# A change to a kernel

A Trainium2 kernel in raw Bass. Each change is traced through the code before it is run; then its result is given, and at the end why.

## The inputs

From the reference program:

~~~python
kernel_name = 'mk_decoder_preln_d1_seqx_r4_887ef1'
~~~

The reference program's inputs, by name, type and shape:

~~~text
x: float32 [8, 112, 512]
ctx_512: float32 [8, 375, 128]
L0_attn_Wq: float32 [512, 512]
L0_attn_Wk: float32 [128, 512]
L0_attn_Wv: float32 [128, 512]
L0_attn_Wp: float32 [512, 512]
L0_xattn_Wq: float32 [2048, 512]
L0_xattn_w_kc_q: float32 [16, 128, 384]
L0_xattn_w_kc_kv: float32 [16, 128, 128]
L0_xattn_W_qr: float32 [16, 384, 64]
L0_xattn_W_kr: float32 [16, 128, 64]
L0_xattn_Wo: float32 [512, 2048]
L0_ffn_gate: float32 [8, 512]
L0_ffn_expert_bias: float32 [8]
L0_ffn_w1: float32 [8, 256, 512]
L0_ffn_w2: float32 [8, 512, 256]
L0_ffn_w3: float32 [8, 256, 512]
L0_ffn_shared_w1: float32 [256, 512]
L0_ffn_shared_w2: float32 [512, 256]
L0_ffn_shared_w3: float32 [256, 512]
~~~

## The kernel

This version passes the check below. Parts that the changes do not touch are left out, as marked.

~~~python
from contextlib import ExitStack
from dataclasses import dataclass
import concourse.bass as bass
from concourse import mybir
F32 = mybir.dt.float32
F32R = mybir.dt.float32r
BF16 = mybir.dt.bfloat16
F16 = mybir.dt.float16
I32 = mybir.dt.int32
U32 = mybir.dt.uint32
ALU = mybir.AluOpType
ACT = mybir.ActivationFunctionType
X = mybir.AxisListType.X
B, T, C = 8, 112, 512
# ... lines 15 to 84 left out
class Route:
# ... lines 86 to 99 left out
    place: object
    slot: object
    slot_u: object
ROUTE_SHAPES = {
# ... lines 104 to 107 left out
    "spread": ([T, EXPERTS, EXPERTS], F32), "place": ([T, HALF, EXPERTS], F32), "slot": ([T, TOP2, HALF], F32),
# ... lines 109 to 139 left out
def locate(dve, own, r, below, prefix, ready):
    blocks_of(dve, own, r, below)
    own.link(dve.scalar_tensor_tensor(r.place[:, :, :], r.start[:, :].unsqueeze(1).broadcast_to([T, HALF, EXPERTS]), 128.0,
                                      prefix.rearrange("p (b e) -> p b e", b=HALF), ALU.mult, ALU.add))
    slots_of(dve, own, r, ready)
def slots_of(dve, own, r, ready):
    own.link(dve.tensor_tensor(r.work[:, :, :, :], r.chosen[:, :, :, :],
                               r.place[:, :, :].unsqueeze(1).broadcast_to([T, TOP2, HALF, EXPERTS]), ALU.mult))
# ... lines 148 to 206 left out
def attention(nc, a, sem, sb, ctx, ident, x_sb, xn2_hl, w_raw, p_raw, mask, stats_all, ow_dram, kvn_dram, kvt_dram, aw_dram,
# ... lines 208 to 219 left out
    PSCALE = 2.0 ** 15
# ... lines 221 to 235 left out
    ow = {p: tile(f"ow{p}", [128, 2, 2, C], F16) for p in (2, 3)}
# ... lines 237 to 251 left out
    routes("best", "which", "whichf", "n_i", "place", "slot")
# ... lines 253 to 281 left out
    ow.update((p, tile(f"ow{p}", [128, 2, 2, C], F16)) for p in (4, 5))
# ... lines 283 to 285 left out
    ow.update((p, tile(f"ow{p}", [128, 2, 2, C], F16)) for p in (6, 7))
# ... lines 287 to 299 left out
    ow_raw = [tile(f"ow_raw{z}", [128, 2, C]) for z in range(2)]
# ... lines 301 to 305 left out
    ow.update((p, tile(f"ow{p}", [128, 2, 2, C], F16)) for p in (0, 1))
# ... lines 307 to 313 left out
    scale, rest, orest = tile("scale", [128, B + 1]), tile("rest", [128, B + 1]), tile("orest", [128, B])
# ... lines 315 to 358 left out
    qw_high, qw_low, ow_scaled, ow_high, ow_low = sem("qw_high"), sem("qw_low"), sem("ow_scaled"), sem("ow_high"), sem("ow_low")
    ow_late = sem("ow_late")
    kv_loaded = [sem(f"kv_loaded{s}") for s in range(HALF)]
    filled, high_copied, emptied = sem("filled"), sem("high_copied"), sem("emptied")
    xs_done, xmax_done, xexp_done, xrec_done, xp_ready = (
        sem("xs_done"), sem("xmax_done"), sem("xexp_done"), sem("xrec_done"), sem("xp_ready"))
    xpv_done, xc_high, xc_low = sem("xpv_done"), sem("xc_high"), sem("xc_low")
    out_done, x_added = sem("xout_done"), sem("x_added")
    blank_ready = sem("blank_ready")
    xn0_ready, slot0_ready, aggregated = sem("xn0_ready"), sem("slot0_ready"), sem("aggregated")
    gate, bias, iota, tri, ones, below, token = (small[name] for name in ("gate", "bias", "iota", "tri", "ones", "below", "token"))
    FIRST_HALF = slice(0, HALF)
    sw_loaded, sd_loaded, sh_high, sh_low = sem("sw_loaded"), sem("sd_loaded"), sem("sh_high"), sem("sh_low")
    SHARED = ((sd_raw[:, 1], sd_hl[:, 0], sd_hl[:, 1]), (sw_raw[:, 1, 0], sw_hl[:, 0, 0], sw_hl[:, 1, 0]),
              (sw_raw[:, 1, 1], sw_hl[:, 0, 1], sw_hl[:, 1, 1]))
    FIRST = ("Q0", "Q1", "H0a", "H0b", "Q2", "H1a", "H1b", "Q3", "H2a", "H2b", "H3a", "H3b")
    STARTS = ("Q0", "A0", "Q1", "A1", "H0a", "H0b", "A2", "Q2", "H1a", "H1b", "Q3", "H2a", "H2b", "B0", "H3a", "H3b",
              "B1", "B2")
    LATER = ("A0", "A1", "A2", "B0", "B1", "B2")
    ROUTED = 2 * HALF
    INSIDE = {3: ("X6",), ROUTED + 3: ("T0",), ROUTED + 5: ("G1", "T2"), ROUTED + 6: ("G3",)}
    BEHIND = {3: ("X7",), ROUTED + 3: ("G0", "T1"), ROUTED + 5: ("G2", "T3"), STEPS: ("C",)}
    AT = {name: n for part in (INSIDE, BEHIND) for n, names in part.items() for name in names}
    def ring(n):
        if n == 0 or (n % HALF == 0 and n < STEPS):
            return FIRST if n == 0 else STARTS
        return LATER[0:4] + INSIDE.get(n, ()) + LATER[4:] + BEHIND.get(n, ())
    def qw_count(u, i):
# ... lines 387 to 399 stand in the diff
        return sum(len(ring(m)) for m in range(n)) + ring(n).index(name)
    def bank_of(n, name):
        return turn_ps[use(n, name) % 3]
    def turned_tiles(part):
        return range(ATILES) if part == "A" else range(ATILES, TILES)
    def turned_cols(part):
        return slice(0, ATILES * 128) if part == "A" else slice(ATILES * 128, OT)
    def width(part):
        return len(turned_tiles(part)) * 128
    def slot(n, k):
        return (TILES * n + k) % SLOTS
    def s_bank(n, k):
        return s_ps[:, (TILES * n + k) % 3, :]
    def batch(n):
        return HALF * (n // (HALF * OCTS)) + n % HALF
    with nc.Block() as block:
        @block.sync
        def _(sp):
            def load_m(p):
                sp.dma_start(raw_m[:, :], a["raw"][p, :, 0:R_KCQ + R_QR]).then_inc(raw_m_loaded, 16)
            def load_q(p):
                o = R_KCQ + R_QR
                sp.dma_start(raw_q[:, :], a["raw"][p, :, o:o + R_WQ]).then_inc(raw_q_loaded, 16)
            def load_b(p):
                o = R_KCQ + R_QR + R_WQ
                sp.dma_start(raw_b[:, :], a["raw"][p, :, o:o + R_KV + R_WO]).then_inc(raw_b_loaded, 16)
            def load_x(j):
                sp.dma_start(x_sb[:, 2 * j:2 * j + 2, :], a["x"][:, 2 * j:2 * j + 2, :]).then_inc(x_loaded[j], 16)
            def load_ctx(b):
                sp.dma_start(ctx_raw[b % 2][:, :, :], a["ctx"][:, b]).then_inc(ctx_loaded[b % 2], 16)
            def load_query_weights(u, i):
                p = 4 * (u % OCTS) + i
                sp.dma_start(qw_raw[:, i, 1, 0:C], aw_dram[p]).then_inc(qw_loaded[i], 16)
# ... lines 433 to 439 stand in the diff
                sp.dma_start(kvr[s][:, :], kvn_dram[HALF * half + s].rearrange("l c d -> l (c d)")).then_inc(kv_loaded[s], 16)
            load_x(0)
            sp.dma_start(ident[:, :], a["ident"]).then_inc(const_loaded, 16)
            for z in range(2):
                sp.dma_start(w_raw[:, 2 * z:2 * z + 2, :], a["wqkv"][:, 2 * z:2 * z + 2, :]).then_inc(wqkv_loaded[z], 16)
            sp.dma_start(qcos[:, :], a["qcos"]).then_inc(tab_loaded, 16)
            sp.dma_start(qsin[:, :], a["qsin"]).then_inc(tab_loaded, 16)
            load_x(1)
            sp.dma_start(mask[:, :, :], a["mask"]).then_inc(mask_loaded, 16)
            load_m(0)
            sp.dma_start(kcos[:, :, :], a["kcos"]).then_inc(rope_tab, 16)
            sp.dma_start(ksin[:, :, :], a["ksin"]).then_inc(rope_tab, 16)
            load_ctx(0)
            load_b(0)
            load_q(0)
            for j in range(2, ROUNDS):
                load_x(j)
            sp.dma_start(p_raw[:, :, :], a["wp"]).then_inc(wp_loaded, 16)
            load_ctx(1)
            for p in range(PAIRS):
                if p + 1 < PAIRS:
                    sp.wait_ge(mt_done, p + 1)
                    load_m(p + 1)
                sp.wait_ge(b_copied, 2 * p + 2)
                if p + 1 < PAIRS:
                    load_b(p + 1)
# ... lines 466 to 542 left out
        def _(pe):
# ... lines 544 to 723 left out
                    return
                tiles = turned_tiles(part)
                if c == 0:
                    pe.wait_ge(xp_ready, TILES * (n - 1) + tiles[-1] + 1)
                bank = x_take(n, f"{part}{c}")
                for j, k in enumerate(tiles):
                    mm = pe.transpose(bank[0:LP, j * 128:(j + 1) * 128], xprob[slot(n - 1, k)][:, c * LP:(c + 1) * LP],
                                      ident[:, :])
                mm.then_inc(filled, 1)
            def gather(n, q):
                if n == 0:
                    return
                wait(pe, xc_low, 2 * (n - 1) + q)
                if n == 1 and q == 0:
                    pe.wait_ge(x1_added, B)
                if q == 0:
                    pe.wait_ge(kvn_low, kvn_count(n - 1))
                kv = kvn[(n - 1) % HALF]
                tok = slice(q * HT, (q + 1) * HT)
                for c in range(LC):
                    pe.wait_ge(emptied, use(n, f"{'AB'[q]}{c}") + 1)
                    mm = mm3(pe, c_ps[:, 0:HT], (kv[:, 0, c * XD:(c + 1) * XD], kv[:, 1, c * XD:(c + 1) * XD]),
                             (pt_hl[:, c, 0, tok], pt_hl[:, c, 1, tok]), start=(c == 0), stop=(c == LC - 1))
                mm.then_inc(xpv_done, 1)
            def x_project(m, i):
                if m < 0:
# ... lines 750 to 762 stand in the diff
            def turn_tokens(b):
                n, name = AT[f"T{b}"], f"T{b}"
                pe.wait_ge(xn0_ready, 2 + b + 1)
                turn(x_take(n, name), xn0, filled)
            def turn_second(b):
                n, name = AT[f"X{b}"], f"X{b}"
                pe.wait_ge(xn0_ready, b - B + 3)
                turn(x_take(n, name), xn0, filled)
            def route_tokens(b):
                n, name = AT[f"G{b}"], f"G{b}"
                pe.wait_ge(high_copied, use(AT[f"T{b}"], f"T{b}") + 1)
                bank = x_take(n, name)
                if b == 0:
                    pe.wait_ge(rows_laid, 16 * 6)
                for k in range(KC):
                    mm = pe.matmul(bank[0:T, 0:EXPERTS], xt0[:, k, :], gate[:, k, :], start=(k == 0), stop=(k == KC - 1))
                mm.then_inc(filled, 1)
            def count_chosen():
                pe.wait_ge(both_ready, 1)
                count_rows(pe, x_take(AT["C"], "C"), route, tri, ones).then_inc(filled, 1)
            def route_part(names):
                for name in names:
                    if name == "C":
                        count_chosen()
                    elif name[0] == "X":
                        turn_second(int(name[1]))
# ... lines 789 to 819 left out
            def later_step(n):
# ... lines 821 to 832 left out
                route_part(INSIDE.get(n, ()))
# ... lines 834 to 840 left out
                route_part(BEHIND.get(n, ()))
# ... lines 842 to 960 left out
        def _(act):
# ... lines 962 to 975 left out
            def exp(i, q):
                act.wait_ge(s_shifted, 2 * i + q + 1)
                act.activation(prob[q][:, :, :, :], prob[q][:, :, :, :], ACT.Exp, scale=SCALE).then_inc(s_exp, 1)
# ... lines 979 to 1026 left out
                act.wait_ge(filled, use(n, name) + 1)
                act.copy(dst, src).then_inc(high_copied, 1)
            def pair_high(n, i):
                high(n, f"Q{i}", qr_hl[i % 2][:, 0, :], bank_of(n, f"Q{i}")[:, 0:HT])
            def x_heads_high(n, i):
                if n == 0 and i == 0:
                    act.wait_ge(a_stored, 16 * PAIRS)
                    act.wait_ge(b_stored, 16 * PAIRS)
                    act.wait_ge(kvt_stored, 16 * B)
                    for z in range(2):
                        act.wait_ge(kvn_stored[z], 16 * (B // 2))
                for j in range(2):
                    h, name = 2 * i + j, f"H{i}{'ab'[j]}"
                    high(n, name, qt_hl[:, 0, :, h * T:(h + 1) * T],
                         bank_of(n, name)[:, 0:HT].rearrange("p (s t) -> p s t", s=HALF))
            def x_probs_high(n, part, c):
                if n:
                    name = f"{part}{c}"
                    act.wait_ge(filled, use(n, name) + 1)
                    act.activation(pt_hl[:, c, 0, turned_cols(part)], bank_of(n, name)[0:LP, 0:width(part)], ACT.Copy,
                                   scale=PSCALE).then_inc(high_copied, 1)
            def x_context_high(n, q):
                if n:
                    act.wait_ge(xpv_done, 2 * (n - 1) + q + 1)
                    act.activation(ctx_hl[q][:, 0, :], c_ps[:, 0:HT], ACT.Copy, scale=1.0 / PSCALE).then_inc(xc_high, 1)
            def exps(n, k):
                z = slot(n, k)
# ... lines 1054 to 1065 stand in the diff
                    act.copy(ow[p][:, 0], ow_raw[p % 2][:, :, :]).then_inc(ow_high, 1)
                else:
                    act.wait_ge(ow_loaded[p % 2], 16 * (p // 2) + 16)
                    act.activation(ow[p][:, 0], ow_raw[p % 2][:, :, :], ACT.Copy, scale=scale[:, B:B + 1]).then_inc(ow_high, 1)
            def context_split_high(n):
                half, s, m = n // (HALF * OCTS), n % HALF, batch(n)
                if n % (HALF * OCTS) >= HALF:
                    return
                act.wait_ge(kv_loaded[s], 32 * half + 32)
                act.wait_ge(scaled, 1)
                if half:
                    act.wait_ge(xpv_done, 2 * (n - HALF + 1))
                act.activation(kvn[s][:, 0, :], kvr[s][:, :], ACT.Copy, scale=scale[0:LP, m:m + 1]).then_inc(kvn_high, 1)
            def shared_high(part):
                act.wait_ge(sw_loaded if part else sd_loaded, 16)
                act.copy(SHARED[part][1], SHARED[part][0]).then_inc(sh_high, 1)
            def tokens_high(b):
                name = f"T{b}"
                n = AT[name]
                act.wait_ge(filled, use(n, name) + 1)
                act.copy(xt0[:, :, :], cols(bank_of(n, name)))
                act.copy(x2_part(0, b), cols(bank_of(n, name))).then_inc(high_copied, 1)
            def second_high(b):
                name = f"X{b}"
                act.wait_ge(filled, use(AT[name], name) + 1)
                act.copy(x2_part(0, b), cols(bank_of(AT[name], name))).then_inc(high_copied, 1)
            def score_exp(b):
                name = f"G{b}"
                act.wait_ge(filled, use(AT[name], name) + 1)
                bank = bank_of(AT[name], name)
                act.activation(bank[0:T, EXPERTS:2 * EXPERTS], bank[0:T, 0:EXPERTS], ACT.Exp, scale=-1.0).then_inc(high_copied, 1)
            def lay_first_rows():
                act.wait_ge(both_ready, 2)
                for b in range(HALF):
                    for r in range(IN_ATTENTION[b]):
                        act.activation(rows_a[:, b, r, 0:C], x_sb[:, b, :], ACT.Identity, bias=kept["shift"][:, r, b:b + 1],
                                       scale=kept["weight"][:, r, b:b + 1]).then_inc(rows_ready, 1)
            def copy_counts():
                high(AT["C"], "C", counts0[:, :], bank_of(AT["C"], "C")[0:T, 0:(HALF + 1) * EXPERTS])
            def route_part(names):
                for name in names:
                    if name == "C":
                        copy_counts()
                    elif name[0] == "X":
                        second_high(int(name[1]))
                    elif name[0] == "T":
                        tokens_high(int(name[1]))
# ... lines 1113 to 1120 stand in the diff
                x_probs_high(n, "A", 2)
                context_split_high(n)
                pair_high(n, 2)
                x_heads_high(n, 1)
                exps(n, 0)
                x_context_high(n, 0)
                pair_high(n, 3)
                x_heads_high(n, 2)
                exps(n, 1)
# ... lines 1130 to 1138 stand in the diff
            def later_step(n):
                u, s = n // HALF, n % HALF
                x_probs_high(n, "A", 0)
                exps(n, 0)
                x_probs_high(n, "A", 1)
                exps(n, 1)
                x_probs_high(n, "A", 2)
                exps(n, 2)
                x_probs_high(n, "B", 0)
                exps(n, 3)
                if s >= 2:
                    x_query_weights_high(u + 1, 2 * (s - 2))
                exps(n, 4)
                x_context_high(n, 0)
# ... lines 1153 to 1160 stand in the diff
                if n == STEPS - 3:
                    shared_high(0)
                if n >= STEPS - 2:
                    shared_high(n - STEPS + 3)
                x_context_high(n, 1)
                route_part(BEHIND.get(n, ()))
            def last_step(n):
                for c in range(LC):
                    x_probs_high(n, "A", c)
                x_probs_high(n, "B", 0)
                x_context_high(n, 0)
                x_probs_high(n, "B", 1)
                x_probs_high(n, "B", 2)
                x_context_high(n, 1)
                route_part(BEHIND[n])
                lay_first_rows()
            for k in range(KC):
                if k % 2 == 0:
                    act.wait_ge(wqkv_loaded[k // 2], 16)
                act.copy(wqkv_hl[:, 0, k, :], w_raw[:, k, :]).then_inc(wqkv_high, 1)
                if k < 2:
                    x_high(0, k)
            copy_v(0, 0)
            for i in range(ROUNDS):
                more = i + 1 < ROUNDS
                p = 2 * i
# ... lines 1187 to 1227 left out
                copy_query_weight(p + 1)
                context_turned_high(p + 1)
                if i:
                    x2_part_high(i, 0)
                    x2_part_high(i, 1)
                copy_turned_query_weight(p + 1)
                if i == 0:
                    act.wait_ge(wp_loaded, 16)
                    act.copy(wp_hl[:, 0], p_raw[:, :, :]).then_inc(wp_high, 1)
                out_squares(p + 1)
                if more:
                    exp(i, 1)
            copy_probs(ROUNDS, 0)
            exp(ROUNDS - 1, 1)
            heads_high(ROUNDS, 0)
            pair_high(0, 1)
            x_heads_high(0, 0)
            pair_high(0, 2)
            copy_probs(ROUNDS, 1)
            x_heads_high(0, 1)
            heads_high(ROUNDS, 1)
            out_weights_high(0)
            exps(0, 0)
            pair_high(0, 3)
            out_weights_high(1)
            x_heads_high(0, 2)
            exps(0, 1)
            exps(0, 2)
            x_heads_high(0, 3)
            exps(0, 3)
            context_split_high(0)
            for k in range(4, TILES):
                exps(0, k)
            for n in range(1, STEPS):
                if n % HALF == 0:
                    start_step(n)
                else:
                    later_step(n)
            last_step(STEPS)
        @block.vector
        def _(dve):
            own = Chain(dve, dve_chain)
            def layernorm(b0, dst, ready):
                dve.wait_ge(x1_added, b0 + 2)
                for q in range(2):
                    dve.bn_stats(stats[:, q, :], x_sb[:, b0 + q, :]).then_inc(dve_chain, 1)
                own.n += 2
                dve.wait_ge(dve_chain, own.base + own.n)
                for q in range(2):
                    dve.bn_aggr(var[:, q, :], stats[:, q, :]).then_inc(dve_chain, 1)
                own.n += 2
                dve.wait_ge(dve_chain, own.base + own.n)
                own.link(dve.tensor_copy(vv[:, :], var[:, :, 1]))
                rsqrt(dve, own.link, vv[:, :], rstd[:, :], newt[:, :], rstd[:, :].bitcast(I32), vv[:, :].bitcast(I32))
                wait(dve, x2t_done, b0)
                for q in range(2):
                    dve.tensor_scalar(dst[q][:, :], x_sb[:, b0 + q, :], var[:, q, 0:1], rstd[:, q:q + 1],
                                      ALU.subtract, ALU.mult).then_inc(ready, 1)
# ... lines 1286 to 1293 left out
            def first_norm(i):
                wait(dve, xt_done, 2 * i)
                wait(dve, norm0_ready, min(i, 2))
                for q in range(2):
                    b = 2 * i + q
                    dve.tensor_scalar(xn[q][:, :], x_sb[:, b, :], mean1[:, b, 0:1], rstd1[:, b:b + 1],
                                      ALU.subtract, ALU.mult).then_inc(xn_ready, 1)
            def x_low(i, q):
                dve.wait_ge(xt_high, 2 * i + q + 1)
                dve.tensor_tensor(xt_hl[q][:, 1], cols(f_ps[q]), xt_hl[q][:, 0], ALU.subtract).then_inc(xt_low, 1)
# ... lines 1304 to 1321 left out
            def shift(i, q):
# ... lines 1323 to 1327 left out
                dve.tensor_tensor(prob[q][:, :, :, :], s4, top[:, :, :].unsqueeze(3).broadcast_to([T, PER, GROUPS, T]),
                                  ALU.subtract).then_inc(s_shifted, 1)
# ... lines 1330 to 1333 left out
            def heads_low(i, q):
                dve.wait_ge(ot_high, 2 * (i - 1) + q + 1)
                dve.tensor_tensor(ot_hl[q][:, 1], cols(b_ps[q]), ot_hl[q][:, 0], ALU.subtract).then_inc(ot_low, 1)
# ... lines 1337 to 1340 left out
            def x2_part_low(i, q):
                c = 2 * (i - 1) + q
                dve.wait_ge(x2_high, c + 1)
                dve.tensor_tensor(x2_part(1, c), cols(b_ps[q]), x2_part(0, c), ALU.subtract).then_inc(x2_low, 1)
# ... lines 1345 to 1352 left out
            def context_turned_low(b):
                dve.wait_ge(kvt_high, b + 1)
                wait(dve, kvt_stored, 16 * b)
                dve.tensor_tensor(kvt_hl[:, 1, 0:L], s_ps[:, 1, 0:L], kvt_hl[:, 0, 0:L], ALU.subtract).then_inc(kvt_low, 1)
            def find_scales():
# ... lines 1358 to 1365 left out
                dve.tensor_scalar(scale[:, :].bitcast(I32), half, float(-(1 << 23)), float(204 << 23), ALU.mult, ALU.add).then_inc(dve_chain, 1)
# ... lines 1367 to 1370 left out
            def context_split_low(n):
# ... lines 1372 to 1375 left out
                dve.scalar_tensor_tensor(kvn[s][:, 1, :], kvr[s][:, :], scale[0:LP, m:m + 1], kvn[s][:, 0, :],
                                         ALU.mult, ALU.subtract).then_inc(kvn_low, 1)
            def low(n, name, dst, src, hi):
                dve.wait_ge(high_copied, use(n, name) + 1)
                dve.tensor_tensor(dst, src, hi, ALU.subtract).then_inc(emptied, 1)
            def pair_low(n, i):
                low(n, f"Q{i}", qr_hl[i % 2][:, 1, :], bank_of(n, f"Q{i}")[:, 0:HT], qr_hl[i % 2][:, 0, :])
            def x_heads_low(n, i):
                for j in range(2):
                    h, name = 2 * i + j, f"H{i}{'ab'[j]}"
                    tok = slice(h * T, (h + 1) * T)
                    low(n, name, qt_hl[:, 1, :, tok], bank_of(n, name)[:, 0:HT].rearrange("p (s t) -> p s t", s=HALF),
                        qt_hl[:, 0, :, tok])
            def probs_low(n, part, c):
                if n:
                    name, tok = f"{part}{c}", turned_cols(part)
                    dve.wait_ge(high_copied, use(n, name) + 1)
                    dve.scalar_tensor_tensor(pt_hl[:, c, 1, tok], bank_of(n, name)[0:LP, 0:width(part)], PSCALE, pt_hl[:, c, 0, tok],
                                             ALU.mult, ALU.subtract).then_inc(emptied, 1)
            def x_context_low(n, q):
                if n:
                    dve.wait_ge(xc_high, 2 * (n - 1) + q + 1)
                    dve.scalar_tensor_tensor(ctx_hl[q][:, 1, :], c_ps[:, 0:HT], 1.0 / PSCALE, ctx_hl[q][:, 0, :],
                                             ALU.mult, ALU.subtract).then_inc(xc_low, 1)
            def maxes(n, k):
                z = slot(n, k)
                dve.wait_ge(xs_done, TILES * n + k + 1)
                dve.tensor_reduce(nmax[:, z:z + 1], s_bank(n, k)[:, 0:L], X, ALU.max, negate=True).then_inc(xmax_done, 1)
            def recips(n, k):
# ... lines 1405 to 1416 stand in the diff
                dve.wait_ge(out_done, 4 * m + 4)
                xb = x_sb[:, batch(m), :]
                if m == 0:
                    dve.wait_ge(scaled, 1)
                dve.scalar_tensor_tensor(xb, o_ps[0:T, :], orest[0:T, batch(m):batch(m) + 1], xb, ALU.mult, ALU.add).then_inc(x_added, 1)
            def norm_stats(m):
                if m >= 0 and m // HALF % OCTS == OCTS - 1:
                    dve.wait_ge(x_added, m + 1)
                    dve.bn_stats(stats_all[:, batch(m), :], x_sb[:, batch(m), :]).then_inc(dve_chain, 1)
                    own.n += 1
            def tokens_normal(b):
                name = f"T{b - 1}"
                if b:
                    dve.wait_ge(filled, use(AT[name], name) + 1)
                else:
                    dve.wait_ge(norm0_ready, 4)
                    dve.wait_ge(rows_laid, 16 * 6)
                dve.tensor_scalar(xn0[:, :], x_sb[:, b, :], norm[0][:, b, 0:1], norm[1][:, b:b + 1],
                                  ALU.subtract, ALU.mult).then_inc(xn0_ready, 1)
            def second_stats():
                for b in (B - 2, B - 1):
                    dve.bn_stats(stats_all[:, b, :], x_sb[:, b, :]).then_inc(dve_chain, 1)
                own.n += 2
                dve.wait_ge(dve_chain, own.base + own.n)
                aggregate(dve, stats_all, norm, slice(B - 2, B), aggregated)
            def second_normal(b):
# ... lines 1443 to 1446 left out
                dve.tensor_scalar(xn0[:, :], x_sb[:, b, :], norm[0][:, b, 0:1], norm[1][:, b:b + 1],
                                  ALU.subtract, ALU.mult).then_inc(xn0_ready, 1)
            def tokens_low(b, kind="T"):
                name = f"{kind}{b}"
                dve.wait_ge(high_copied, use(AT[name], name) + 1)
                dve.tensor_tensor(x2_part(1, b), cols(bank_of(AT[name], name)), x2_part(0, b), ALU.subtract).then_inc(emptied, 1)
# ... lines 1453 to 1465 left out
                        tokens_low(int(name[1]), name[0])
                    else:
                        score_one(int(name[1]))
            def early_part(n):
                if n == 3:
                    second_normal(B - 2)
                if n == ROUTED + 3:
                    tokens_normal(0)
                if n == ROUTED + 5:
                    tokens_normal(2)
            def late_part(n):
                if n == 1:
                    second_stats()
                if n == 3:
                    second_normal(B - 1)
                if n == ROUTED + 1:
                    dve.wait_ge(dve_chain, own.base + own.n)
                    aggregate(dve, stats_all, norm, FIRST_HALF, aggregated)
                if n == ROUTED + 2:
                    dve.wait_ge(rows_laid, 16 * 6)
                    own.link(dve.tensor_tensor(below[:, :, :], iota[:, :].unsqueeze(1).broadcast_to([T, EXPERTS, EXPERTS]),
                                               iota[:, :].unsqueeze(2).broadcast_to([T, EXPERTS, EXPERTS]), ALU.is_lt))
                if n == ROUTED + 3:
                    tokens_normal(1)
                if n == ROUTED + 5:
                    tokens_normal(3)
# ... lines 1492 to 1503 stand in the diff
                maxes(n, 0)
                x_context_low(n, 0)
                recips(n, 0)
                pair_low(n, 3)
                x_heads_low(n, 2)
                maxes(n, 1)
                maxes(n, 2)
                recips(n, 1)
                probs_low(n, "B", 0)
                recips(n, 2)
                x_heads_low(n, 3)
                maxes(n, 3)
                probs_low(n, "B", 1)
                recips(n, 3)
                probs_low(n, "B", 2)
                maxes(n, 4)
                maxes(n, 5)
                recips(n, 4)
                maxes(n, 6)
                recips(n, 5)
                recips(n, 6)
                x_context_low(n, 1)
            def later_step(n):
                maxes(n, 0)
                probs_low(n, "A", 0)
                maxes(n, 1)
                recips(n, 0)
# ... lines 1531 to 1536 stand in the diff
                probs_low(n, "B", 0)
# ... lines 1538 to 1543 stand in the diff
                x_add(n - 2)
                route_part(INSIDE.get(n, ()))
# ... lines 1546 to 1556 stand in the diff
                for c in range(LC):
                    probs_low(n, "A", c)
                probs_low(n, "B", 0)
                x_add(n - 2)
                x_context_low(n, 0)
                probs_low(n, "B", 1)
                norm_stats(n - 2)
                probs_low(n, "B", 2)
                dve.wait_ge(dve_chain, own.base + own.n)
                aggregate(dve, stats_all, norm, slice(HALF, B - 1), aggregated)
                dve.wait_ge(emptied, use(AT["G3"], "G3") + 1)
                pick(dve, own, route, bias)
                mark(dve, own, route, iota, both_ready)
                x_context_low(n, 1)
                weigh(dve, own, route)
                own.link(dve.tensor_tensor(route.weight[:, :, :], route.weight[:, :, :],
                                           norm[1][:, FIRST_HALF].unsqueeze(1).broadcast_to([T, TOP2, HALF]), ALU.mult))
                dve.scalar_tensor_tensor(kept["shift"][:, :, :], route.weight[:, :, :], -1.0,
                                         norm[0][:, FIRST_HALF, 0].unsqueeze(1).broadcast_to([T, TOP2, HALF]),
                                         ALU.mult, ALU.mult).then_inc(both_ready, 1)
                round_counts()
                dve.wait_ge(emptied, use(AT["C"], "C") + 1)
                locate(dve, own, route, below, counts0[:, 0:HALF * EXPERTS], slot0_ready)
                x_add(n - 1)
                norm_stats(n - 1)
                dve.wait_ge(norm0_ready, 5)
                for b in range(HALF, B - 1):
                    dve.tensor_scalar(kept["fxn"][:, b - HALF, :], x_sb[:, b, :], norm[0][:, b, 0:1], norm[1][:, b:b + 1],
                                      ALU.subtract, ALU.mult).then_inc(kept["fxn_ready"], 1)
# ... lines 1586 to 1592 left out
            for k in range(KC):
                dve.wait_ge(wqkv_high, k + 1)
                dve.tensor_tensor(wqkv_hl[:, 1, k, :], w_raw[:, k, :], wqkv_hl[:, 0, k, :],
                                  ALU.subtract).then_inc(wqkv_low, 1)
# ... lines 1597 to 1681 left out
        def _(pool):
# ... lines 1683 to 1718 left out
            def query_weights_low(u, i):
                if u < TURNS:
                    pool.wait_ge(qw_high, qw_count(u, i))
                    pool.tensor_tensor(qw[:, i, 1, :], qw_raw[:, i, 1, :], qw[:, i, 0, :],
                                       ALU.subtract).then_inc(qw_low, 1)
            def scale_out_weights(p):
                pool.wait_ge(ow_loaded[p % 2], 16 * (p // 2) + 16)
                if p == 0:
                    pool.wait_ge(scaled, 1)
                raw = ow_raw[p % 2][:, :, :].rearrange("p j n -> p (j n)")
                pool.tensor_tensor(raw, raw, scale[:, B:B + 1].broadcast_to([128, 2 * C]), ALU.mult).then_inc(ow_scaled, 1)
            def out_weights_low(p):
                pool.wait_ge(ow_high, p + 1)
                pool.tensor_tensor(ow[p][:, 1], ow_raw[p % 2][:, :, :], ow[p][:, 0], ALU.subtract).then_inc(ow_low, 1)
            def shared_low(part):
                pool.wait_ge(sh_high, part + 1)
                raw, high, low = SHARED[part]
                pool.tensor_tensor(low, raw, high, ALU.subtract).then_inc(sh_low, 1)
# ... lines 1737 to 1747 left out
            def first_half_ends():
# ... lines 1749 to 1755 left out
                own.link(pool.tensor_tensor(jump[:, :], jump[:, :], limit[:, :], ALU.subtract))
# ... lines 1757 to 1762 left out
            clear_squares()
            first_root(2, 4)
            pool.wait_ge(rope_tab, 32)
            rope_context(0)
            rope_add(0, 0)
            for i in range(ROUNDS):
                more = i + 1 < ROUNDS
                p = 2 * i
                rope_add(i, 1)
                rope_context(p + 1)
                if i == 0:
                    first_root(4, B)
                if not more:
                    for w in range(4):
                        query_weights_low(0, w)
                normalise(i, 0)
                if more:
                    rope_context(p + 2)
                    rope_add(i + 1, 0)
                if i == 0:
                    pool.wait_ge(wp_high, 1)
                    pool.tensor_tensor(wp_hl[:, 1], p_raw[:, :, :], wp_hl[:, 0], ALU.subtract).then_inc(wp_low, 1)
                normalise(i, 1)
            scale_out_weights(0)
            scale_out_weights(1)
            out_weights_low(0)
            x_normalise(0, 0)
# ... lines 1790 to 1797 stand in the diff
                    x_normalise(n, k)
                    if n == 2 and k == 1:
                        pool.wait_ge(aggregated, B + 2)
                        norm_scales(pool, own, norm, slice(B - 2, B), rsqrt_steps_of_pool)
                        pool.sem_inc(norm0_ready, 1)
                    if n == ROUTED + 2 and k == 1:
# ... lines 1804 to 1811 stand in the diff
                    pool.wait_ge(filled, use(AT["X7"], "X7") + 1)
                    lay_blank()
                if 2 <= n < 2 + EXPERTS:
                    pool.dma_start(w13_dram[n - 2], a["w13"][n - 2]).then_inc(w_cast, 16)
                if 2 + EXPERTS <= n < 4 + EXPERTS:
                    z = n - 2 - EXPERTS
                    es = slice(z * EXPERTS // 2, (z + 1) * EXPERTS // 2)
                    pool.dma_start(w2_dram[:, es], a["w2"][:, es]).then_inc(w_cast, 16)
                if s >= 2:
                    query_weights_low(u + 1, 2 * (s - 2) + 1)
                if n == STEPS - 3:
                    shared_low(0)
                if n >= STEPS - 2:
                    shared_low(n - STEPS + 3)
            pool.wait_ge(aggregated, B + 2 + B - 1)
            norm_scales(pool, own, norm, slice(HALF, B - 1), rsqrt_steps_of_pool)
            pool.sem_inc(norm0_ready, 1)
            first_half_tokens()
            pool.wait_ge(slot0_ready, 1)
            first_half_ends()
            pool.sem_inc(norm0_ready, 1)
    spent = [(x, 16) for x in x_loaded] + [(x, 2 * 32) for x in kv_loaded] + [(x, 16) for x in wqkv_loaded]
    return w13, w2, rows_a, spent
def experts(nc, a, sem, sb, ident, x_sb, xt_hl, sw_hl, sd_hl, stats_all, dve_chain, chain_end, slots_dram, done_dram, w13_dram, w2_dram,
            w_cast, xg_late, norm, small, kept, both_ready, rows_ready, rows_a, s_ps, gu_done, norm0_ready, w_loaded, w13, w2, spent, out):
    UNITS = HALVES * HC
    ALL = BLOCKS
# ... lines 1839 to 1844 left out
    with ExitStack() as ctx:
# ... lines 1846 to 1877 left out
        to = tile("to", [128, BLOCKS, (ROW - C) // 2], I32)
# ... lines 1879 to 1912 left out
        with nc.Block() as block:
# ... lines 1914 to 2096 left out
            def _(act):
# ... lines 2098 to 2103 left out
                def lay_row(b, r):
                    act.activation(rows_a[:, b, r, 0:C], x_sb[:, b, :], ACT.Identity, bias=kept["shift"][:, r, b:b + 1],
                                   scale=kept["weight"][:, r, b:b + 1]).then_inc(rows_ready, 1)
                def score_exp():
                    act.wait_ge(gate_done, 1)
                    act.activation(route.score[:, :, :], g_ps[0:T, 0:HALF * EXPERTS].rearrange("p (b e) -> p b e", b=HALF), ACT.Exp,
                                   scale=-1.0).then_inc(gate_exp, 1)
# ... lines 2111 to 2146 left out
            def _(dve):
                own = Chain(dve, dve_chain)
                own.loop(chain_end[0])
                def normalise(b):
                    dve.tensor_scalar(xn[:, b - HALF, :], x_sb[:, b, :], mean[:, b, 0:1], rstd[:, b:b + 1],
                                      ALU.subtract, ALU.mult).then_inc(xn_ready, 1)
                def tokens_low(s):
# ... lines 2154 to 2156 left out
                    dve.tensor_tensor(xt_hl[:, 1, :, late], xt[:, :, tok], xt_hl[:, 0, :, late], ALU.subtract).then_inc(t_low, 1)
# ... lines 2158 to 2163 left out
                def place():
# ... lines 2165 to 2170 left out
                    own.link(dve.tensor_tensor(route.place[:, :, :], g_ps[0:T, 0:n].rearrange("p (b e) -> p b e", b=HALF),
                                               over_batches(first), ALU.add))
                    own.link(dve.tensor_tensor(behind[:, :, :], route.place[:, :, :], over_batches(limit), ALU.is_ge))
# ... lines 2174 to 2176 left out
                    own.link(dve.tensor_tensor(route.place[:, :, :], route.place[:, :, :], behind[:, :, :], ALU.add))
                    slots_of(dve, own, route, slot_ready)
                def owners():
                    n_f, start, last = route.n_f, route.start, ends[0:1, 0, EXPERTS - 1:EXPERTS]
                    own.link(dve.tensor_tensor(n_f[0:1, :], n_f[0:1, :], start[0:1, :], ALU.add))
                    own.link(dve.scalar_tensor_tensor(ends[:, 1, :], n_f[0:1, :], last, ends[:, 0, :], ALU.add, ALU.subtract))
# ... lines 2183 to 2205 left out
                def shared_hidden_low(u):
# ... lines 2207 to 2209 left out
                    dve.tensor_tensor(hs_hl[:, 1, m, tok], hs[:, m, tok], hs_hl[:, 0, m, tok], ALU.subtract).then_inc(hs_low, 1)
# ... lines 2211 to 2243 left out
                place()
# ... lines 2245 to 2329 left out
~~~

## The check

Each version is built for the chip and then run in the instruction-level simulator with its race detector on. The run must end, and the outputs must be finite and agree with the reference within bounds. A version can fail by a data race, a semaphore race, a deadlock, NaN or inf, wrong values, a read of memory that it has not written, or a refusal by the build. The simulator fills memory that was never written with NaN and refuses most reads of bytes that still belong to an earlier tile. The race detector takes semaphore waits and drains, with what follows from them, as order. Queue order serves between TensorE's matmuls and transposes, except in the row-tile case below; on another engine it does not order a compute instruction's write after an earlier compute instruction's read, whatever the distance. It also counts as data races, when nothing orders them, two engines on one PSUM bank and 32-partition quadrant, reads included; two matmuls from different row tiles of one tiling mode into one bank and quadrant; and two Pool instructions in which different Q7 cores both read or both write the same 16 partitions, the cores being counted from each operand's start partition. A wait on an engine's compute instruction covers its earlier compute instructions. Most reads of SBUF or PSUM bytes last written under another tensor's name are refused, padding included.

## Change 1, to the kernel above

~~~diff
--- before.py
+++ after.py
@@ -387,13 +387,14 @@
         return 4 * u + i + 1
     def pair_of(m, i):
         return 4 * (m // HALF % OCTS) + i
-    EARLY = 4
-    HIGHS = {(1, 1): 2, (1, 3): 3, (3, 0): 4, (4, 2): 5, (5, 0): 6, (5, 2): 7}
-    LOWS = {(1, 2): 2, (1, 4): 3}
-    LATE_LOWS = {(3, 1): (4, 0), (3, 2): (4, 1), (4, 3): (5, 0), (4, 4): (5, 1),
-                 (5, 1): (6, 0), (5, 2): (6, 1), (5, 4): (7, 0), (5, 5): (7, 1)}
-    def halves_done(p):
-        return p + 1 if p < EARLY else 2 * (p - EARLY) + 2
+    EARLY = 2
+    HIGH_BEFORE = {(4, "Q0"): 4, (4, "Q1"): 5}
+    HIGH_AFTER = {(0, "H3"): 2, (1, "B1"): 3, (4, "B2"): 6, (5, "B1"): 7}
+    LOW_BEFORE = {(4, "Q1"): ((4, 0),), (4, "H0"): ((4, 1),), (4, "Q2"): ((5, 0), (5, 1)),
+                  (1, "context"): ((2, 0),), (1, "B2"): ((2, 1),), (1, "end"): ((3, 0),), (2, "context"): ((3, 1),),
+                  (5, "A2"): ((6, 0),), (5, "context"): ((6, 1),), (5, "end"): ((7, 0),), (6, "context"): ((7, 1),)}
+    def low_count(p, j):
+        return 2 * (p - EARLY) + j + 1
     def kvn_count(n):
         return HALF * (n // (HALF * OCTS)) + n % HALF + 1
     def use(n, name):
@@ -433,7 +434,10 @@
                 sp.dma_start(qw_raw[:, i, 1, C:C + XD], a["kr"][:, p]).then_inc(qw_loaded[i], 16)
             def load_out_weights(p):
                 if p >= 2:
-                    sp.wait_ge(ow_low if p - 2 < EARLY else ow_late, halves_done(p - 2))
+                    if p - 2 < EARLY:
+                        sp.wait_ge(ow_low, p - 1)
+                    else:
+                        sp.wait_ge(ow_late, low_count(p - 2, 1))
                 sp.dma_start(ow_raw[p % 2][:, :, :], ow_dram[p]).then_inc(ow_loaded[p % 2], 16)
             def load_context(half, s):
                 sp.dma_start(kvt[s][:, :, :].bitcast(F32), kvt_dram[HALF * half + s]).then_inc(kv_loaded[s], 16)
@@ -750,13 +754,16 @@
                     return
                 q = i // 2
                 p = pair_of(m, i)
-                pe.wait_ge(ow_low if p < EARLY else ow_late, halves_done(p))
+                if p < EARLY:
+                    pe.wait_ge(ow_low, p + 1)
                 pe.wait_ge(xc_low, 2 * m + q + 1)
                 if i == 0:
                     wait(pe, x_added, m)
                 for j in range(2):
                     h = 2 * (i % 2) + j
                     tok = slice(h * T, (h + 1) * T)
+                    if p >= EARLY:
+                        pe.wait_ge(ow_late, low_count(p, j))
                     mm = mm3(pe, o_ps[0:T, :], (ctx_hl[q][:, 0, tok], ctx_hl[q][:, 1, tok]),
                              (ow[p][:, 0, j, :], ow[p][:, 1, j, :]), start=(i == 0 and j == 0), stop=(i == 3 and j == 1))
                 mm.then_inc(out_done, 1)
@@ -1054,12 +1061,13 @@
                 act.wait_ge(xmax_done, TILES * n + k + 1)
                 act.activation(xprob[z][:, 0:L], s_bank(n, k)[:, 0:L], ACT.Exp, bias=nmax[:, z:z + 1],
                                accum_out=esum[:, z:z + 1]).then_inc(xexp_done, 1)
-                if (n, k) in HIGHS:
-                    out_weights_high(HIGHS[n, k])
             def x_query_weights_high(u, i):
                 if u < TURNS:
                     act.wait_ge(qw_loaded[i], 32 * u + 32)
                     act.copy(qw[:, i, 0, :], qw_raw[:, i, 1, :]).then_inc(qw_high, 1)
+            def weights_high(table, n, place):
+                if (n, place) in table:
+                    out_weights_high(table[n, place])
             def out_weights_high(p):
                 if p < EARLY:
                     act.wait_ge(ow_scaled, p + 1)
@@ -1113,8 +1121,10 @@
                     else:
                         score_exp(int(name[1]))
             def start_step(n):
+                weights_high(HIGH_BEFORE, n, "Q0")
                 pair_high(n, 0)
                 x_probs_high(n, "A", 0)
+                weights_high(HIGH_BEFORE, n, "Q1")
                 pair_high(n, 1)
                 x_probs_high(n, "A", 1)
                 x_heads_high(n, 0)
@@ -1130,9 +1140,11 @@
                 exps(n, 2)
                 x_probs_high(n, "B", 0)
                 x_heads_high(n, 3)
+                weights_high(HIGH_AFTER, n, "H3")
                 exps(n, 3)
                 x_probs_high(n, "B", 1)
                 x_probs_high(n, "B", 2)
+                weights_high(HIGH_AFTER, n, "B2")
                 for k in range(4, TILES):
                     exps(n, k)
                 x_context_high(n, 1)
@@ -1153,8 +1165,10 @@
                 context_split_high(n)
                 route_part(INSIDE.get(n, ()))
                 x_probs_high(n, "B", 1)
+                weights_high(HIGH_AFTER, n, "B1")
                 exps(n, 5)
                 x_probs_high(n, "B", 2)
+                weights_high(HIGH_AFTER, n, "B2")
                 exps(n, 6)
                 if s >= 2:
                     x_query_weights_high(u + 1, 2 * (s - 2) + 1)
@@ -1405,12 +1419,11 @@
                 z = slot(n, k)
                 dve.wait_ge(xexp_done, TILES * n + k + 1)
                 dve.reciprocal(erec[:, z:z + 1], esum[:, z:z + 1]).then_inc(xrec_done, 1)
-                if (n, k) in LATE_LOWS:
-                    late_weights_low(*LATE_LOWS[n, k])
-            def late_weights_low(p, j):
-                dve.wait_ge(ow_high, p + 1)
-                dve.scalar_tensor_tensor(ow[p][:, 1, j], ow_raw[p % 2][:, j, :], scale[:, B:B + 1], ow[p][:, 0, j],
-                                         ALU.mult, ALU.subtract).then_inc(ow_late, 1)
+            def weights_low(n, place):
+                for p, j in LOW_BEFORE.get((n, place), ()):
+                    dve.wait_ge(ow_high, p + 1)
+                    dve.scalar_tensor_tensor(ow[p][:, 1, j], ow_raw[p % 2][:, j, :], scale[:, B:B + 1], ow[p][:, 0, j],
+                                             ALU.mult, ALU.subtract).then_inc(ow_late, 1)
             def x_add(m):
                 if m < 0:
                     return
@@ -1492,12 +1505,15 @@
             def start_step(n):
                 pair_low(n, 0)
                 probs_low(n, "A", 0)
+                weights_low(n, "Q1")
                 pair_low(n, 1)
                 probs_low(n, "A", 1)
+                weights_low(n, "H0")
                 x_heads_low(n, 0)
                 probs_low(n, "A", 2)
                 x_add(n - 2)
                 context_split_low(n)
+                weights_low(n, "Q2")
                 pair_low(n, 2)
                 x_heads_low(n, 1)
                 norm_stats(n - 2)
@@ -1531,6 +1547,7 @@
                 probs_low(n, "A", 1)
                 maxes(n, 2)
                 recips(n, 1)
+                weights_low(n, "A2")
                 probs_low(n, "A", 2)
                 maxes(n, 3)
                 recips(n, 2)
@@ -1538,6 +1555,7 @@
                 maxes(n, 4)
                 recips(n, 3)
                 early_part(n)
+                weights_low(n, "context")
                 x_context_low(n, 0)
                 recips(n, 4)
                 context_split_low(n)
@@ -1546,11 +1564,13 @@
                 probs_low(n, "B", 1)
                 maxes(n, 5)
                 norm_stats(n - 2)
+                weights_low(n, "B2")
                 probs_low(n, "B", 2)
                 maxes(n, 6)
                 recips(n, 5)
                 recips(n, 6)
                 late_part(n)
+                weights_low(n, "end")
                 x_context_low(n, 1)
                 route_part(BEHIND.get(n, ()))
             def last_step(n):
@@ -1790,8 +1810,6 @@
             out_weights_low(1)
             for k in range(1, TILES):
                 x_normalise(0, k)
-                if k in (4, 5):
-                    scale_out_weights(k - 2)
             for n in range(1, STEPS):
                 u, s = n // HALF, n % HALF
                 for k in range(TILES):
@@ -1804,8 +1822,6 @@
                         pool.wait_ge(aggregated, B + 2 + HALF)
                         norm_scales(pool, own, norm, FIRST_HALF, rsqrt_steps_of_pool)
                         pool.sem_inc(norm0_ready, 1)
-                    if (n, k) in LOWS:
-                        out_weights_low(LOWS[n, k])
                     if s >= 2 and k == 4:
                         query_weights_low(u + 1, 2 * (s - 2))
                 if n == 4:
~~~

### Trace

1. The hunks, in order.
- Tables: `EARLY` goes from 4 to 2. `HIGHS`, `LOWS` and `LATE_LOWS` become `HIGH_BEFORE`, `HIGH_AFTER` and `LOW_BEFORE`, keyed by (step, place). `halves_done` becomes `low_count`.
- SP: loads into `ow_raw[p % 2]` wait on `ow_low` for p = 2, 3 and on `ow_late` after that.
- PE: `x_project` waits `ow_low` per pair for p < 2, else `ow_late` per half j.
- ACT: the hook in `exps` goes; `weights_high` is added and called in `start_step` and `later_step`.
- DVE: the hook in `recips` goes; `weights_low` is added and called in the same two functions.
- Pool: `scale_out_weights(2)` and `(3)`, and `out_weights_low(2)` and `(3)`, go.

2. SP waits. For p = 2 the wait is `ow_low >= 1`, for p = 3 it is `ow_low >= 2`. Pool still runs `out_weights_low(0)` and `(1)` before step 1, so both are met. For p = 4 it is `low_count(2, 1)` = 2, for p = 5 it is 4, for p = 6 it is 6, for p = 7 it is 8. Each low reads `ow_raw[p % 2]` after `ow_high`, so a wait on the second low would also cover the high's read. These counts agree with the table.

3. DVE lows. Are they issued in the order that `low_count` presumes? Step 1 gives (2,0) at "context", (2,1) at "B2", (3,0) at "end". Step 2 gives (3,1). Step 4 gives (4,0), (4,1), (5,0), (5,1). Steps 5 and 6 give (6,0), (6,1), (7,0), (7,1). Counts run 1 to 12 and the last, (7,1), is 12 = 2·(7−2)+1+1. The order holds. Operands are SBUF F16 and F32 with a [128, 1] pointer scalar, the same form that the removed late low used. `ow_late` gets DVE increments only.

4. Removed Pool work. `scale_out_weights(2)` and `(3)` scaled `ow_raw` in place. With p ≥ `EARLY`, the ACT high now uses the `else` branch with `scale=scale[:, B:B + 1]`, and the DVE low multiplies by the same scalar. The data is scaled exactly once for any pair whose high is run. The ACT branch also waits `ow_loaded[p % 2]` for `16 * (p // 2) + 16`, 32 for p = 2 and p = 3. That part closes on those lines.

5. ACT highs. `ow_high` is a plain count, and each low waits `ow_high >= p + 1`, so every p from 0 to 7 must be issued in order. Calls by hand:
- p = 0 and 1: `out_weights_high(0)` and `out_weights_high(1)` stand in the printed prologue. Count 2.
- p = 2: the key is `(0, "H3")` in `HIGH_AFTER`. It must be looked up with n = 0.
- p = 3: key `(1, "B1")`, in `later_step(1)`.
- p = 4, 5: keys `(4, "Q0")` and `(4, "Q1")`, in `start_step(4)`.
- p = 6: `(4, "B2")`; p = 7: `(5, "B1")`.

6. Is `(0, "H3")` ever looked up? `weights_high(HIGH_AFTER, n, "H3")` appears only inside `start_step`. The ACT driver is `for n in range(1, STEPS)`, so `start_step` first runs with n = 4 (`n % HALF == 0`). Step 0 is written out by hand: `exps(0, 2)`, `x_heads_high(0, 3)`, `exps(0, 3)`, `context_split_high(0)`, then `exps(0, k)`. No hunk touches it and it has no call of `weights_high`. In the old version p = 2 came from the hook in `exps` at (1, 1), which is removed, so no left-out line issued it. The high of pair 2 is therefore never issued.

7. What follows in step 1. ACT reaches `weights_high(HIGH_AFTER, 1, "B1")` and runs `out_weights_high(3)`. Its load waited only for `ow_low >= 2`, so it arrives, and `ow_high` becomes 3. DVE stands at `weights_low(1, "context")` with `dve.wait_ge(ow_high, 3)`. The wait meant for pair 2 is met by pair 3.

8. The DVE instruction then reads `ow[2][:, 0, 0]` as its last operand. The only writers of `ow[p][:, 0]` are the two branches of `out_weights_high(p)`, and none ran for p = 2. So these bytes were never written under this name: either NaN fill or an older tensor's bytes. Such a read is refused on any schedule that reaches it.

9. The same instruction reads `ow_raw[0][:, 0, :]`. The load of pair 2 increments `ow_loaded[0]`, and nobody now waits for 32 there. ACT waited for `ow_loaded[1]` only.

10. Could a deadlock come first? DVE is held before `x_context_low(1, 0)` until ACT passes "B1". ACT needs PE's turn of B1; if PE first runs `x_project(0, 0)`, it waits `xc_low >= 1`, which DVE withholds, and all stop. PE's `later_step` order is left out, so this stays open. `gather(1, 0)` itself needs only earlier lows and the bank releases that DVE has already made. Before "context", DVE has done `probs_low` for A0 to B0, so the ring bank for B1 (freed by A2) is available.

11. Further on, even if the bad read were let through: `weights_low(1, "end")` waits `ow_high >= 4`. The next increment is at `(4, "Q0")`, while ACT needs DVE's `maxes` of step 2 before that. This is a certain hang, but it comes later than the read of step 8.

12. Weighing. The skipped high of pair 2 is certain. The first effect that the printed lines support is the DVE read of never-written `ow[2]` in step 1, with a hang at "end" behind it, or earlier if PE's hidden order projects before turning B1. The forecast is the refused read.

Verdict before the run: it reads memory that it has not written, or goes out of bounds (chance of passing: 2 in 100).

### Result

The version read memory that it had not written, or went out of bounds.

~~~text
RuntimeError: Attempt to read data for sbuf tensor ow2 (id: 50) accessed memory that's potentially conflicting with
  - xt_hl0 (line 163, 
~~~

## Trying a fix

Steps 6 and 8 found it: `(0, "H3")` is never looked up, so `ow2` (id 50) is read unwritten. The message gives line 163 for `xt_hl0`, an older tensor there, and is cut after it. A repair can supply that one call in ACT's hand-written step 0.

~~~diff
--- before.py
+++ after.py
@@ -1269,4 +1269,5 @@
             exps(0, 2)
             x_heads_high(0, 3)
+            weights_high(HIGH_AFTER, 0, "H3")
             exps(0, 3)
             context_split_high(0)
~~~

Pair 2's high now waits for `ow_loaded[0]` at 32 and precedes pair 3's, so `ow_high` counts pairs in order and the lows of steps 1 and 2 read written bytes. Every other table key meets a printed call. The risk is a hidden SP order that issues load 2 too late for step 0, or an unfinished older tile under `ow2`; Pool's `out_weights_low(0)` precedes that load, which makes the second unlikely. Chance of passing: 86 in 100.

The patched version passed the check.

The run bears out the cause: with pair 2's high issued in step 0, the read passes; the patched version was not run on a chip. It is a cure, and adds only the call that the table's key `(0, "H3")` asks for, so no part of the change is given up. The forecast's two risks, a hidden SP order and an unfinished older tile under `ow2`, rested on left-out lines; the pass shows that load 2 comes in time and that the check finds no race with the older tile.

## Why change 1 failed

The deciding rule is the check's: most reads of SBUF or PSUM bytes last written under another tensor's name are refused, and this one was. Before the change, `HIGHS` held pair 2 under (1, 1), a key that `exps` did look up in step 1, and Pool's low waited for that count. A chip would be harmed too, by the code: the low half would be formed against stale bytes, with the hang at "end" behind it; not run.

The trace in hindsight. The forecast before the run was right, and steps 6 to 8 decided it. Step 8 left open NaN fill or an older tensor's bytes; the message points to the latter. An aside is false: step 10 says that the ring bank for B1 was freed by A2. With `turn_ps[use(n, name) % 3]` and step 1's ring A0, A1, A2, B0, B1, B2, B1 takes the bank that A1 used; DVE has done that low too, so the bank is available as the step says. Step 10 also says that `gather(1, 0)` needs only earlier lows and bank releases; by its code it waits for `x1_added` at `B` as well. The doubt of step 10 rested on left-out PE lines; the result shows that the read was met first. The hang in step 11 comes from the same missing call; the patched version does not have it, since ACT's high for pair 2 increments `ow_high`, and pair 3's high then brings the count to the 4 wanted at "end".

To carry over. When the keys of a table of work and the places that look them up change, look up every key in the driver, above all for a first step written out by hand; and remember that a shared count such as `ow_high` can be met by the next item when one is skipped.
